# A change to a kernel

A Trainium2 kernel in Tile. Each change is traced through the code before it is run; then its result is given, and at the end why.

## The inputs

From the reference program:

~~~python
kernel_name = 'mk_hybrid_d2_jaxref_r8_0173d2'
~~~

The reference program's inputs, by name, type and shape:

~~~text
L0_attn_a_u: float32 [8, 512, 128]
L0_attn_a_a_params: float32 [64]
L0_attn_a_B_w: float32 [128, 128]
L0_attn_a_C_w: float32 [128, 128]
L0_attn_a_D: float32 [128]
L0_attn_b_Wq: float32 [4, 128, 128]
L0_attn_b_bq: float32 [4, 128]
L0_attn_b_Wk: float32 [4, 128, 128]
L0_attn_b_bk: float32 [4, 128]
L0_attn_b_Wv: float32 [4, 128, 128]
L0_attn_b_bv: float32 [4, 128]
L0_attn_b_Wo: float32 [4, 128, 128]
L0_attn_b_bo: float32 [4, 128]
L0_attn_b_W1: float32 [4, 128, 512]
L0_attn_b_b1: float32 [4, 512]
L0_attn_b_W2: float32 [4, 512, 128]
L0_attn_b_b2: float32 [4, 128]
L0_attn_b_ln1_s: float32 [4, 128]
L0_attn_b_ln1_b: float32 [4, 128]
L0_attn_b_ln2_s: float32 [4, 128]
L0_attn_b_ln2_b: float32 [4, 128]
L0_attn_b_lnf_s: float32 [128]
L0_attn_b_lnf_b: float32 [128]
L0_ffn_W1: float32 [512, 128]
L0_ffn_b1: float32 [512]
L0_ffn_W2: float32 [128, 512]
L0_ffn_b2: float32 [128]
L0_ffn_scale: float32 []
L1_attn_a_ln1_g: float32 [128]
L1_attn_a_ln1_b: float32 [128]
L1_attn_a_Wqkv: float32 [128, 384]
L1_attn_a_bqkv: float32 [384]
L1_attn_a_Wo: float32 [128, 128]
L1_attn_a_bo: float32 [128]
L1_attn_a_ln2_g: float32 [128]
L1_attn_a_ln2_b: float32 [128]
L1_attn_a_W1: float32 [128, 512]
L1_attn_a_b1: float32 [512]
L1_attn_a_W2: float32 [512, 128]
L1_attn_a_b2: float32 [128]
L1_attn_b_up_w: float32 [256, 128]
L1_attn_b_gate_w: float32 [256, 128]
L1_attn_b_conv_w: float32 [256, 4]
L1_attn_b_conv_b: float32 [256]
L1_attn_b_q_w: float32 [64, 256]
L1_attn_b_k_w: float32 [64, 256]
L1_attn_b_g_w: float32 [64, 256]
L1_attn_b_g_b: float32 [64]
L1_attn_b_tau_w: float32 [64, 256]
L1_attn_b_tau_b: float32 [64]
L1_attn_b_ig_w1: float32 [16, 256]
L1_attn_b_ig_w2: float32 [256, 16]
L1_attn_b_ig_b2: float32 [256]
L1_attn_b_residual_weight: float32 [256]
L1_attn_b_norm_weight: float32 [256]
L1_attn_b_down_w: float32 [128, 256]
L1_ffn_norm_scale: float32 [128]
L1_ffn_w_router: float32 [8, 128]
L1_ffn_w_up: float32 [8, 704, 128]
L1_ffn_w_down: float32 [8, 128, 352]
~~~

## The kernel

This version passes the check below. Parts that the changes do not touch are left out, as marked.

~~~python
import math
from contextlib import ExitStack, contextmanager
import numpy as np
import concourse.bass as bass
import concourse.tile as tile
from concourse import mybir
from concourse._compat import with_exitstack
F32 = mybir.dt.float32
I32 = mybir.dt.int32
AF = mybir.ActivationFunctionType
ALU = mybir.AluOpType
AX = mybir.AxisListType
PSUM = bass.MemoryType.PSUM
SYNC = mybir.DependencyInfo(mybir.DependencyClass.Sync, mybir.DependencyReason.DATA)
P = 128
B = 8
# ... lines 17 to 23 stand in the diff
def braid(steps, width=2, lag=4):
    steps, live = iter(steps), []
    more = True
    while more or live:
# ... lines 28 to 32 left out
        for one in list(live):
# ... lines 34 to 36 left out
def pipeline(make, count, ages, side=None, every=0, first=0):
    live = {}
    done = 0
    for now in range(min(ages), count + max(ages)):
        for age in ages:
            n = now - age
            if 0 <= n < count:
                if n not in live:
                    live[n] = make(n)
                next(live[n], None)
            done += 1
            if side is not None and now >= first and done % every == 0:
                next(side, None)
ORDER = mybir.DependencyInfo(mybir.DependencyClass.NoSync, mybir.DependencyReason.DATA)
@contextmanager
def in_program_order(tc, *loose):
    block = tc.nc.cur_bb
    first = len(block.bb.instructions)
    yield
    assert tc.nc.cur_bb is block
    engines = (mybir.EngineType.PE, mybir.EngineType.DVE, mybir.EngineType.Activation, mybir.EngineType.Pool)
    last = {}
    for i in block.bb.instructions[first:]:
        if i.engine in engines:
            group = next((one[i.name] for one in loose if i.name in one), None)
            before = last.setdefault(i.engine, {})
            for other, names in before.items():
                if group is None or other != group:
                    for name in names:
                        tc.add_manual_dep(i, name, ORDER, reason="the order in which it is written")
            if group is None:
                before.clear()
            before.setdefault(group, []).append(i.name)
class Net:
    def __init__(self, ctx, tc, drams, offsets):
        self.tc, self.nc = tc, tc.nc
        self.drams, self.offsets = drams, offsets
        self.const = ctx.enter_context(tc.tile_pool(name="const", bufs=1))
        self.small = ctx.enter_context(tc.tile_pool(name="small", bufs=4))
        self.bufs = {}
        self.turn = 0
        self.x = self.const.tile([P, B * NT, D], F32, name="x")
        self.packs = {}
    @contextmanager
    def working(self):
        with self.tc.tile_pool(name="work", bufs=2, side="right") as self.work:
            yield
    @contextmanager
    def banks(self, **bufs):
        before = self.bufs
        with self.tc.tile_pool(name="psum", bufs=2, space=PSUM, reuse_waits="tile") as self.psum:
            self.bufs = bufs
            yield
        self.bufs = before
    def ps(self, shape, tag="a"):
        tag = tag if tag in self.bufs else "a"
        return self.psum.tile(shape, F32, tag=tag, name=f"ps_{tag}", bufs=self.bufs[tag])
    def load(self, name, pool=None, queue=None, parts=1, rows=None):
        dram = self.drams[name]
        n = dram.shape[1]
        if rows:
            dram = dram.to_broadcast([rows, n])
        t = (pool or self.const).tile([dram.shape[0], n], dram.dtype, name=f"w_{name}")
        step = -(-n // parts)
        for at in range(0, n, step):
            to = min(at + step, n)
            (queue or self.nc.sync).dma_start(t[:, at:to], dram[:, at:to])
        fields = {}
        for key, (at, shape) in self.offsets[name].items():
            v = t[:, at : at + math.prod(shape)]
            if len(shape) == 2:
                v = v.rearrange("p (a b) -> p a b", b=shape[1])
            elif len(shape) == 3:
                v = v.rearrange("p (a b c) -> p a b c", b=shape[1], c=shape[2])
            fields[key] = v
        self.packs[name] = fields
        return fields
    def evac(self, out, in_):
        self.turn += 1
        if self.turn % 2:
            self.nc.scalar.copy(out, in_)
        else:
            self.nc.vector.tensor_copy(out, in_)
    def rsqrt(self, out, in_, n, eps, scale=1.0):
# ... lines 121 to 128 left out
        st = self.small.tile([P, n, 6], F32, name="ln_st")
        mv = self.small.tile([P, n, 2], F32, name="ln_mv")
        rs = self.small.tile([P, n], F32, name="ln_rs")
# ... lines 132 to 136 left out
    def norm_end(self, src, dst, found, split=False):
        nc = self.nc
        mv, rs = found
# ... lines 140 to 152 left out
    def flip(self, src, dst, scale=None, bias=None, tag="b"):
        nc = self.nc
        pt = self.ps([P, NT, P], tag)
        for t in range(NT):
            nc.tensor.transpose(pt[:, t, :], src[:, t, :], self.ident)
        flat = pt.rearrange("p t d -> p (t d)")
# ... lines 159 to 178 left out
    with tc.tile_pool(name="rot", bufs=1) as pool, tc.tile_pool(name="rot_t", bufs=2) as tmp:
# ... lines 180 to 219 left out
        for at in range(0, lv, 4):
# ... lines 221 to 239 left out
        nc.vector.tensor_scalar(dg, k.ident, k.col["D"], None, ALU.mult)
# ... lines 241 to 250 left out
    with tc.tile_pool(name="lora", bufs=2) as pool:
# ... lines 252 to 260 left out
            left = pool.tile([4, 2, D], F32, name="left")
            nc.vector.tensor_scalar(left, pt[:, 0:2, :], k.col["scale"][0:4, :], None, ALU.mult)
# ... lines 263 to 293 left out
        braid((steps(b) for b in range(B)), lag=2)
# ... lines 295 to 302 left out
def mlp_down(k, g, w2):
    nc = k.nc
    py = k.ps([P, NT, D], "c")
    for t in range(NT):
        for c in range(4):
            nc.tensor.matmul(
# ... lines 309 to 321 stand in the diff
    w = k.packs["e"]
    col, row = k.col, k.packs["erow"]
    H, DK, L, WIDTH = 16, 8, 4, 3
    with tc.tile_pool(name="enc1", bufs=1) as one, tc.tile_pool(name="enc", bufs=2) as pool:
# ... lines 326 to 349 left out
                nc.vector.scalar_tensor_tensor(xb, z, math.sqrt(D), w["pos"], ALU.mult, ALU.add)
# ... lines 351 to 395 left out
            nc.vector.tensor_tensor(kv, kv, w["own"], ALU.mult)
            yield
            at = pool.tile([P, NT, D], F32, name="at")
# ... lines 399 to 459 left out
        with in_program_order(tc):
            pipeline(
                steps,
                L * B,
                (2, 0, -1, 3, -2, 1, 0, 2, -1, 4, 1, 0, 2, 1, 0, 2, 1, 0, 3, -2),
            )
# ... lines 466 to 472 stand in the diff
        one = stack.enter_context(tc.tile_pool(name="cau1", bufs=1))
        top = one.tile([P, 2, B], F32, name="top")
        within = stack.enter_context(ExitStack())
        pool = within.enter_context(tc.tile_pool(name="cau", bufs=2))
# ... lines 477 to 482 left out
        made = {}
# ... lines 484 to 599 left out
        def all_rounds():
            run(keyed(0))
            valued(0)
            waiting, after = [], []
            po = None
            for n in range(10 * B + 4):
                b, j = divmod(n, 10)
                if b < B:
# ... lines 608 to 610 left out
                    waiting.append(turn[j] + (scores(b, turn[j][2]),))
                if len(waiting) > 2 or b == B and waiting:
                    of, p, cells, prs = waiting.pop(0)
# ... lines 614 to 673 left out
        else:
# ... lines 675 to 678 left out
            pb = k.ps([P, B])
            nc.tensor.matmul(pb, w["block8"], prod, start=True, stop=True)
            worst = k.small.tile([P, 1], F32, name="worst")
            nc.vector.tensor_reduce(worst, pb, AX.X, ALU.max)
# ... lines 683 to 689 stand in the diff
        yield
        z = pool.tile([P, NT, D], F32, name="z", bufs=3)
        k.norm_end(x, z, found, split=True)
        k.add_bias(z, row["l_bo"])
        yield
        pt = k.ps([P, NT, P], "b")
# ... lines 696 to 702 left out
        found = k.norm_start(z)
# ... lines 704 to 706 left out
        k.norm_end(z, hn, found, split=True)
# ... lines 708 to 719 left out
        py = k.ps([P, NT, D], "c")
# ... lines 721 to 730 left out
def blend(*streams):
    live = [[iter(one), 0, n] for one, n in streams]
    while live:
        one = min(live, key=lambda l: (l[1] + 1) / l[2])
        one[1] += 1
        if next(one[0], live) is live:
            live.remove(one)
def blank_slots(k, groups):
    nc, tc = k.nc, k.tc
    slots = []
    for i, seqs in enumerate(groups):
        n = tiles_of(seqs)
        one = tc.dram_tile([n * P, D + 2], F32, name=f"slots{i}")
# ... lines 744 to 746 left out
class Group:
    def __init__(self, number, first, seqs, slots, given):
        self.number, self.first, self.seqs = number, first, seqs
        self.n = seqs * NT
        self.tiles = tiles_of(seqs)
        self.slots, self.given = slots, given
# ... lines 753 to 769 stand in the diff
        tc = self.k.tc
        if rows:
            tc.declare_no_dep(made.ins, group=rows[0].name, reason="no two of them write the same row")
            tc.add_manual_dep(made.ins, rows[0].name, SYNC, reason="what it overwrites")
        group = rows[0].name if rows else made.ins.name
        tc.add_to_no_dep_group(group, made.ins)
        self.loose[made.ins.name] = group
        rows.append(made.ins)
    def steps(self, b):
# ... lines 779 to 781 left out
        at = (b - g.first) * NT
        st = k.small.tile([P, NT, 6], F32, name="ln_st")
        mv = k.small.tile([P, NT, 2], F32, name="ln_mv")
        v = k.small.tile([P, 2, NT], F32, name="m_v")
        rs = k.small.tile([P, 2, NT], F32, name="m_rs")
# ... lines 787 to 793 left out
        to = g.xn[:, at : at + NT, 0:D]
        up = k.small.tile([P, NT], F32, name="m_up")
# ... lines 796 to 813 left out
        pt = k.ps([P, NT, P], "b")
        for t in range(NT):
            nc.tensor.transpose(pt[:, t, :], to[:, t, :], k.ident)
        xt = self.pool.tile([P, NT, P], F32, name="xnt", bufs=2)
        nc.scalar.activation(xt, pt, AF.Copy, scale=k.col["m_ns"])
        yield
        ps = k.ps([P, NT, self.E], "b")
# ... lines 821 to 824 left out
    def choose(self, g):
        k, nc, pool, E = self.k, self.k.nc, self.pool, self.E
        w = k.packs["m"]
        n, TILES, BIG = g.n, g.tiles, 1.0e30
        i_ = g.number
        r = pool.tile([P, 7, n, E], F32, name="rt")
        s = g.s
        e, key, hot1, s2, hot2, hot, at = (r[:, i] for i in range(7))
# ... lines 833 to 836 left out
        nc.vector.tensor_scalar(g.xn[:, :, D], w["slot"][:, 0:n], float(n * P), None, ALU.add)
# ... lines 838 to 852 left out
        flat = hot.rearrange("p t e -> p (t e)")
        parts = k.ps([P, 2, n, E], "b")
        nc.tensor.matmul(parts[:, 0], w["before"], flat, start=True, stop=True)
        nc.tensor.matmul(parts[:, 1], k.all1, flat, start=True, stop=True)
        by = pool.tile([P, 3, E, n], F32, name="rby")
        num, run, res = (by[:, i] for i in range(3))
# ... lines 859 to 874 left out
        steps = w["iota"][:, None, 0:n].to_broadcast([P, E, n])
# ... lines 876 to 892 left out
        g.pos = pool.tile([P, 2, n], I32, name=f"rpos{i_}")
        for i, one in enumerate((hot1, hot2)):
# ... lines 895 to 897 left out
        nc.vector.tensor_scalar(m[:, 6:8, :], m[:, 6:8, :], float(TILES * P - 1), None, ALU.min)
        nc.vector.tensor_copy(g.pos, m[:, 6:8, :])
        nc.vector.tensor_copy(g.xn[:, :, D + 1], m[:, 6, :])
# ... lines 901 to 907 stand in the diff
            q[0:1, 1, None, :].to_broadcast([1, TILES, E]),
            ALU.is_ge,
        )
        nc.vector.tensor_reduce(ex, own, AX.X, ALU.add)
# ... lines 912 to 918 stand in the diff
        nc.vector.tensor_reduce(m[:, 1, :], e, AX.X, ALU.add)
        nc.vector.reciprocal(m[:, 2, :], m[:, 1, :])
        nc.vector.tensor_tensor(e, e, wide(2), ALU.mult)
        yield
# ... lines 923 to 933 stand in the diff
                    in_=g.xn[:, t, :],
# ... lines 935 to 949 stand in the diff
        TILES, HID, ALL = g.tiles, self.HID, g.n * P
        fours = {}
        class Four:
            pass
        def fetch(f):
            if f * 4 >= TILES:
# ... lines 956 to 963 stand in the diff
        def turned(f):
# ... lines 965 to 967 left out
            m = one.m
# ... lines 969 to 981 stand in the diff
                first[:, 0:m], first[:, 0:m], -float(ALL), one.xr[:, 0:m, D], ALU.mult, ALU.add
            )
            nc.vector.tensor_tensor(one.to[:, 0:m], first[:, 0:m], none[:, 0:m], ALU.add)
        def across(hid):
# ... lines 986 to 1012 stand in the diff
            g.ready.extend(fresh)
            fresh.clear()
            if i < TILES:
# ... lines 1016 to 1025 left out
                pg, pv = k.ps([P, HID]), k.ps([P, HID])
                xt = one.xt[:, j, :]
                nc.tensor.matmul(pg, xt, w["experts"][:, bass.ds(o + HID, HID)], start=True, stop=True)
# ... lines 1029 to 1078 stand in the diff
        for t in range(NT):
            xt = k.x[:, b * NT + t, :]
            for i in range(2):
                at = q * NT + t
                nc.vector.scalar_tensor_tensor(
                    xt, g.got[q][i][:, t, :], g.c[:, i, at : at + 1], xt, ALU.mult, ALU.add
# ... lines 1085 to 1184 stand in the diff
    0.33330005407333374,
    -0.24954558908939362,
# ... lines 1187 to 1193 left out
def gated_steps(k, one, pool):
    nc = k.nc
# ... lines 1196 to 1202 stand in the diff
    first = one.tile([P, RANK], F32, name="first")
# ... lines 1204 to 1210 left out
    ones = one.tile([P, 1], F32, name="ones_col")
# ... lines 1212 to 1219 left out
    rows = [slice(0, 64), slice(64, 128)]
    cw = col["g_cw"]
    def tmp(name, bufs=1):
        return pool.tile([P, S], F32, name=name, bufs=bufs)
    def steps(pair):
        two = [2 * pair, 2 * pair + 1]
# ... lines 1226 to 1233 stand in the diff
        zts = []
        for z in zs:
            pt = k.ps([P, NT, P], "b")
# ... lines 1237 to 1243 left out
        for hb in range(2):
# ... lines 1245 to 1247 left out
                nc.tensor.matmul(px, w["up"][:, c * P : (c + 1) * P], zts[hb], start=True, stop=True)
# ... lines 1249 to 1258 left out
        for hb in range(2):
# ... lines 1260 to 1262 left out
        for hb in range(2):
# ... lines 1264 to 1275 left out
        pg, pt = keyed(2), keyed(3)
        gb = col["g_gb"]
        nc.scalar.activation(tau, pt, AF.Sigmoid, bias=col["g_tb"])
        nc.scalar.activation(v, pg, AF.Identity, bias=gb)
        nc.scalar.activation(r, pg, AF.Relu, bias=gb)
        nc.scalar.activation(u, v, AF.Abs)
# ... lines 1282 to 1288 stand in the diff
                    t = at + j
# ... lines 1290 to 1298 left out
        nc.scalar.activation(u, u, AF.Exp, scale=-1.0)
# ... lines 1300 to 1309 left out
        ke, qe = tmp("ke", 2), tmp("qe", 2)
# ... lines 1311 to 1313 left out
        nc.scalar.activation(qe, pq, AF.Copy, scale=K**-0.5)
# ... lines 1315 to 1324 left out
                nc.tensor.matmul(pn[:, t, i, :], sq[i][:, t * P : (t + 1) * P], w["two"], start=True, stop=True)
# ... lines 1326 to 1328 left out
        nc.scalar.activation(lg, g, AF.Ln, bias=tiny)
        nc.vector.tensor_scalar(nn, pn, 1e-24, None, ALU.max)
        nc.gpsimd.tensor_tensor(rn, nn[:, :, 0, :], k.mhalf[:, 0:1, None].to_broadcast([P, NT, 2]), ALU.pow)
# ... lines 1332 to 1345 stand in the diff
        nc.vector.tensor_tensor(lg, lg, tau, ALU.mult)
        yield
        nc.vector.tensor_tensor(lg, lg, cum, ALU.add)
        last = cum.rearrange("p (c t) -> p c t", t=P)[:, :, P - 1]
        ends = k.small.tile([P, NT], F32, name="g_end")
        edges = k.small.tile([P, NT], F32, name="g_edge")
# ... lines 1352 to 1355 left out
        nc.vector.tensor_scalar(k.bad[:, 2 + 2 * pair : 3 + 2 * pair], most[:, 0:1], BOUND, None, ALU.is_gt)
        nc.scalar.activation(lg, lg, AF.Exp)
# ... lines 1358 to 1364 stand in the diff
                    vts[hb][:, t, :], vts[hb][:, t, :], rn[:, t, hb : hb + 1], px[:, j, :], ALU.mult, ALU.mult
# ... lines 1366 to 1375 left out
        pt = k.ps([P, NT - 1, P], "b")
# ... lines 1377 to 1381 left out
        for hb in range(2):
            acc = pool.tile([P, NT, P], F32, name="acc")
# ... lines 1384 to 1399 stand in the diff
        for hb in range(2):
            sg = pool.tile([P, 2, S], F32, name="sg")
            for c in range(2):
                pg = k.ps([P, S])
# ... lines 1404 to 1407 left out
        for vc in range(2):
            vs = slice(vc * P, (vc + 1) * P)
            pos = [k.ps([P, S]), k.ps([P, S])]
            for c in range(NT):
                at = slice(c * P, (c + 1) * P)
                for hb in range(2):
# ... lines 1414 to 1420 stand in the diff
                nc.vector.tensor_tensor(xg, xg, sgs[hb][:, vc, :], ALU.mult)
            yield
        done = []
        for hb in range(2):
            b, xg, x2 = two[hb], shs[hb], sgs[hb]
            nc.scalar.activation(x2, xg, AF.Square)
            py, pz = k.ps([P, NT, D], "c"), k.ps([P, NT], "b")
# ... lines 1428 to 1439 left out
        for b, py, rs in done:
# ... lines 1441 to 1445 left out
def gated_general(k):
# ... lines 1447 to 1449 left out
    col = k.col
    DI, K, C = 256, 64, 64
    NC = S // C
    with tc.tile_pool(name="gen1", bufs=1) as one, tc.tile_pool(name="gen", bufs=2) as pool:
# ... lines 1454 to 1459 left out
        ones = one.tile([P, 1], F32, name="ones_col")
        nc.gpsimd.memset(ones, 1.0)
        for pair in range(B // 2):
            zts, shs, sgs = [], [], []
            vt = pool.tile([P, NC, DI], F32, name="vt", bufs=1)
# ... lines 1465 to 1475 left out
                    nc.tensor.matmul(px, w["up"][:, c * P : (c + 1) * P], zt, start=True, stop=True)
# ... lines 1477 to 1506 left out
                        nc.tensor.matmul(px[rows, j, :], zts[hb][:, at], w["up"], start=True, stop=True)
# ... lines 1508 to 1523 left out
            def tmp(name):
                return pool.tile([P, S], F32, name=name, bufs=1)
# ... lines 1526 to 1617 left out
            st = pool.tile([P, NC, DI], F32, name="st", bufs=1)
# ... lines 1619 to 1629 left out
            for hb in range(2):
# ... lines 1631 to 1660 left out
                for t in range(NT):
                    xt = k.x[:, b * NT + t, :]
                    nc.vector.scalar_tensor_tensor(xt, py[:, t, :], rs[:, t : t + 1], xt, ALU.mult, ALU.add)
@with_exitstack
def net_kernel(ctx: ExitStack, tc: tile.TileContext, drams, offsets, out):
    nc = tc.nc
    k = Net(ctx, tc, drams, offsets)
    for b in range(B):
        nc.sync.dma_start(k.xb(b), drams["u"][b].rearrange("(t p) d -> p t d", p=P))
    k.ident = k.load("ident", queue=nc.scalar)["ident"]
# ... lines 1671 to 1678 stand in the diff
    nc.gpsimd.memset(k.all1, 1.0)
    k.blank = k.const.tile([P, D + 2], F32, name="blank")
# ... lines 1681 to 1690 left out
    work = ExitStack()
# ... lines 1692 to 1694 left out
    k.load("f", w_f.enter_context(tc.tile_pool(name="w_f", bufs=1, side="right")), nc.scalar)
    k.row = k.load("row", queue=nc.gpsimd, rows=P)
    k.load("erow", p_e, nc.gpsimd, rows=P)
# ... lines 1698 to 1704 stand in the diff
    w_a.close()
    slots = [blank_slots(k, one) for one in GROUPS]
    with k.banks(**usual):
# ... lines 1708 to 1710 left out
    w_e.close()
    late = ctx.enter_context(tc.tile_pool(name="w_m", bufs=1))
# ... lines 1713 to 1718 stand in the diff
        lora_block(k)
    w_f.close()
    nc.sync.dma_start(saved, flat)
# ... lines 1722 to 1732 stand in the diff
        pw = k.ps([1, P])
        nc.tensor.transpose(pw, worst, k.ident)
        flag = k.const.tile([1, 1], F32, name="flag")
# ... lines 1736 to 1739 left out
    with tc.If(large > 0):
        nc.sync.dma_start(flat, saved)
        slots = [blank_slots(k, one) for one in GROUPS]
# ... lines 1743 to 1763 stand in the diff
        self.rows, self.dtype = rows, dtype
        self.parts, self.offsets, self.at = [], {}, 0
    def add(self, name, a):
        a = np.asarray(a)
        assert a.dtype == self.dtype and a.shape[0] <= self.rows, (name, a.dtype, a.shape)
        flat = a.reshape(a.shape[0], -1)
        if a.shape[0] < self.rows:
            flat = np.concatenate([flat, np.zeros((self.rows - a.shape[0], flat.shape[1]), self.dtype)])
        self.parts.append(flat)
        self.offsets[name] = (self.at, tuple(a.shape[1:]))
        self.at += flat.shape[1]
    def array(self):
        return np.ascontiguousarray(np.concatenate(self.parts, axis=1))
# ... lines 1777 to 1789 left out
    half = D // 2
    freq = np.exp(np.arange(half, dtype=f) * f(-math.log(10000.0) / (half - 1))).astype(f)
    pos = ((np.arange(S, dtype=f) + f(1.0))[:, None] * freq[None, :]).astype(f).astype(np.float64)
    pos = np.concatenate([np.sin(pos), np.cos(pos)], axis=-1).astype(f)
# ... lines 1794 to 1821 left out
def _layout(inp):
    c = _constants()
    x = {name: np.asarray(a) for name, a in inp.items()}
    ae, be, fe = (lambda n: x["L0_attn_a_" + n]), (lambda n: x["L0_attn_b_" + n]), (lambda n: x["L0_ffn_" + n])
    la, lb, lf = (lambda n: x["L1_attn_a_" + n]), (lambda n: x["L1_attn_b_" + n]), (lambda n: x["L1_ffn_" + n])
    zeros = lambda *s: np.zeros(s, np.float32)
    ident = Pack(P)
# ... lines 1829 to 1848 left out
    wqkv, bqkv = la("Wqkv"), la("bqkv")
# ... lines 1850 to 1859 left out
    again = Pack(P)
# ... lines 1861 to 1870 left out
    experts = np.concatenate([lf("w_up").transpose(0, 2, 1), down], axis=2)
# ... lines 1872 to 1885 left out
    col = Pack(P)
# ... lines 1887 to 1902 left out
    col.add("g_rw", lb("residual_weight").reshape(2, P).T)
# ... lines 1904 to 1917 stand in the diff
    return arrays, {n: p.offsets for n, p in packs.items()}
def kernel(**inputs):
# ... lines 1920 to 1924 left out
    for name, a in laid.items():
        arrays[f"in_{name}_dram"] = a
        drams[name] = nc.dram_tensor(f"in_{name}_dram", a.shape, mybir.dt.from_np(a.dtype), kind="ExternalInput").ap()
# ... lines 1928 to 1932 left out
~~~

## The check

Each version is built for the chip and then run in the instruction-level simulator with its race detector on. The run must end, and the outputs must be finite and agree with the reference within bounds. A version can fail by a data race, a semaphore race, a deadlock, NaN or inf, wrong values, a read of memory that it has not written, or a refusal by the build. The simulator fills memory that was never written with NaN and refuses most reads of bytes that still belong to an earlier tile. Tile gives a tile its slot at its first write; tiles of one tag take their slots in the order in which the code first writes them, while other ready work may be reordered; a deadlock over slots is found when the kernel is built.

## Change 1, to the kernel above

~~~diff
--- before.py
+++ after.py
@@ -17,7 +17,7 @@
 S = 512
 D = 128
 NT = S // P
-GROUPS = ((3, 5), (4, 4))
+GROUPS = ((4, 4), (2, 4, 2))
 MOST = max(max(g) for g in GROUPS)
 def tiles_of(seqs):
     return (2 * seqs * S + 8 * (P - 1)) // P
@@ -309,13 +309,11 @@
                 py[:, t, :], g[:, c, t * P : (t + 1) * P], w2[:, c, :], start=(c == 0), stop=(c == 3)
             )
     return py
-def project(k, at, w, bias=None, tag="c"):
+def project(k, at, w, tag="c"):
     nc = k.nc
     py = k.ps([P, NT, D], tag)
     for t in range(NT):
-        nc.tensor.matmul(py[:, t, :], at[:, t * P : (t + 1) * P], w, start=True, stop=bias is None)
-        if bias is not None:
-            nc.tensor.matmul(py[:, t, :], k.ones, bias[0:1], start=False, stop=True)
+        nc.tensor.matmul(py[:, t, :], at[:, t * P : (t + 1) * P], w, start=True, stop=True)
     return py
 def encoder_block(k):
     nc, tc = k.nc, k.tc
@@ -466,7 +464,7 @@
 def attention_block(k, o, general=False):
     nc, tc = k.nc, k.tc
     w = k.packs["l"]
-    col, row = k.col, k.row
+    col, row = k.col, k.packs["lrow"]
     H, DK = 16, 8
     BOUND = 60.0
     with ExitStack() as stack:
@@ -683,7 +681,7 @@
             nc.vector.tensor_scalar(k.bad[:, 0:1], worst, BOUND, None, ALU.is_gt)
 def attended_steps(k, o, pool):
     nc = k.nc
-    w, col, row = k.packs["l"], k.col, k.row
+    w, col, row = k.packs["l"], k.col, k.packs["lrow"]
     def steps(b):
         x = k.xb(b)
         found = k.norm_start(x)
@@ -753,17 +751,17 @@
         self.rows, self.back, self.got, self.ready = [], [], {}, []
 class Experts:
     E, HID, ROW = 8, 352, 1088
-    def __init__(self, k, slots, keep, room, out=None):
-        self.k, self.keep, self.pool, self.out = k, keep, room, out
+    def __init__(self, k, name, slots, keep, room, work=None, out=None):
+        self.k, self.name, self.keep, self.pool, self.p3, self.out = k, name, keep, room, work, out
         self.loose = {}
-        self.groups = []
+        self.groups, self.todo = [], []
         first = 0
         for i, (seqs, taken, given) in enumerate(slots):
-            g = Group(i, first, seqs, taken, given)
-            g.xn = room.tile([P, g.n, D + 2], F32, name=f"xn{i}")
-            g.s = room.tile([P, g.n, self.E], F32, name=f"rs{i}")
-            self.groups.append(g)
+            self.groups.append(Group(i, first, seqs, taken, given))
             first += seqs
+        for i, g in enumerate(self.groups):
+            g.xn = room.tile([P, g.n, D + 2], F32, name=f"xn{i % 2}")
+            g.s = room.tile([P, g.n, self.E], F32, name=f"rs{i % 2}")
     def group_of(self, b):
         return next(g for g in self.groups if g.first <= b < g.first + g.seqs)
     def apart(self, rows, made):
@@ -901,7 +899,7 @@
         yield
         own = pool.tile([1, TILES, E], F32, name="rown")
         ex = pool.tile([1, TILES], F32, name="rex")
-        g.off = self.keep.tile([1, TILES], I32, name=f"roff{i_}")
+        g.off = self.keep.tile([1, TILES], I32, name=f"{self.name}_off{i_}")
         nc.vector.tensor_tensor(
             own,
             w["iota"][0:1, 0:TILES, None].to_broadcast([1, TILES, E]),
@@ -912,7 +910,7 @@
         nc.vector.tensor_scalar(ex, ex, float(E - 1), float(self.ROW), ALU.min, ALU.mult)
         nc.vector.tensor_copy(g.off, ex)
         yield
-        g.c = self.keep.tile([P, 2, n], F32, name=f"rc{i_}")
+        g.c = self.keep.tile([P, 2, n], F32, name=f"{self.name}_c{i_}")
         nc.vector.tensor_tensor(e, s, wide(0), ALU.subtract)
         nc.scalar.activation(e, e, AF.Exp)
         yield
@@ -923,11 +921,14 @@
         for i, one in enumerate((hot1, hot2)):
             nc.vector.tensor_tensor(key, one, e, ALU.mult)
             nc.vector.tensor_reduce(g.c[:, i, :], key, AX.X, ALU.add)
-        yield
-    def scatter(self, g):
+        self.todo.extend((g, t, i) for t in range(g.n) for i in range(2))
+        yield
+    def posts(self, many, upto=0):
         nc = self.k.nc
-        for t in range(g.n):
-            for i in range(2):
+        while many and not (upto and all(len(g.back) == g.tiles for g in self.groups[:upto])):
+            given = [g for g in self.groups if g.ready]
+            if self.todo and sum(len(g.ready) for g in given) < 5:
+                g, t, i = self.todo.pop(0)
                 made = nc.gpsimd.indirect_dma_start(
                     out=g.slots,
                     out_offset=bass.IndirectOffsetOnAxis(ap=g.pos[:, i, t : t + 1], axis=0),
@@ -935,15 +936,24 @@
                     in_offset=None,
                 )
                 self.apart(g.rows, made)
-                yield
-    @contextmanager
-    def tiling(self):
-        tc, nc = self.k.tc, self.k.nc
-        with tc.tile_pool(name="moe3", bufs=3, reuse_waits="tile") as self.p3:
-            self.hids = [self.p3.tile([P, 3, P], F32, name=f"hid{i}", bufs=1) for i in range(3)]
-            for one in self.hids:
-                nc.gpsimd.memset(one[:, 2, self.HID - 2 * P :], 0.0)
-            yield
+                many -= 1
+            elif given:
+                g = given[0]
+                yr, to = g.ready.pop(0)
+                made = nc.gpsimd.indirect_dma_start(
+                    out=g.given,
+                    out_offset=bass.IndirectOffsetOnAxis(ap=to, axis=0),
+                    in_=yr,
+                    in_offset=None,
+                )
+                self.apart(g.back, made)
+                many -= 1
+            yield
+    def hidden(self):
+        self.hids = [self.p3.tile([P, 3, P], F32, name=f"hid{i}", bufs=1) for i in range(3)]
+        for one in self.hids:
+            self.k.nc.gpsimd.memset(one[:, 2, self.HID - 2 * P :], 0.0)
+        return self.hids
     def tiles(self, g):
         k, tc, nc, p3 = self.k, self.k.tc, self.k.nc, self.p3
         w = k.packs["m"]
@@ -956,8 +966,9 @@
                 return
             one = fours[f] = Four()
             one.m = min(4, TILES - 4 * f)
-            one.xr = p3.tile([P, 4, D + 2], F32, name="xr")
+            one.xr = p3.tile([P, 4, D + 2], F32, name="xr", bufs=3)
             rows = slice(4 * f * P, (4 * f + one.m) * P)
+            assert len(g.rows) == 2 * g.n
             got = nc.sync.dma_start(one.xr[:, 0 : one.m, :], g.slots[rows].rearrange("(t p) d -> p t d", p=P))
             for row in g.rows:
                 tc.add_manual_dep(got.ins, row.name, SYNC, reason="any of them may write here")
@@ -969,13 +980,14 @@
             pt = k.ps([P, 4, P], "b")
             for j in range(m):
                 nc.tensor.transpose(pt[:, j, :], one.xr[:, j, 0:D], k.ident)
-            one.xt = p3.tile([P, 4, P], F32, name="xt")
+            one.xt = p3.tile([P, 4, P], F32, name="xt", bufs=2)
             nc.scalar.activation(one.xt[:, 0:m, :], pt[:, 0:m, :], AF.Copy, scale=k.col["m_ns"])
-            first = p3.tile([P, 4], F32, name="first")
-            none = p3.tile([P, 4], F32, name="none")
+            first = p3.tile([P, 4], F32, name="first", bufs=2)
+            none = p3.tile([P, 4], F32, name="none", bufs=2)
             held = one.xr[:, 0:m, D + 1]
             slot = w["slot"][:, 4 * f : 4 * f + m]
-            one.to = p3.tile([P, 4], I32, name="to", bufs=10)
+            one.to = p3.tile([P, 4], I32, name="to", bufs=6)
+            one.yr = p3.tile([P, 4, D], F32, name="yr", bufs=4)
             nc.vector.scalar_tensor_tensor(none[:, 0:m], held, 0.0, slot, ALU.is_lt, ALU.mult)
             nc.vector.tensor_tensor(first[:, 0:m], held, slot, ALU.is_equal)
             nc.vector.scalar_tensor_tensor(
@@ -986,27 +998,21 @@
             pt = k.ps([P, 3, P], "b")
             for q in range(3):
                 nc.tensor.transpose(pt[:, q, :], hid[:, q, :], k.ident)
-            gt = p3.tile([P, 3, P], F32, name="gt")
-            k.evac(gt, pt)
+            gt = p3.tile([P, 3, P], F32, name="gt", bufs=2)
+            nc.scalar.copy(gt, pt)
             return gt
         def down(i, o, gt):
             one, j = fours[i // 4], i % 4
-            if j == 0:
-                one.py = k.ps([P, 4, D], "c")
-                one.yr = p3.tile([P, 4, D], F32, name="yr", bufs=10)
+            py = k.ps([P, D], "y")
             for q in range(3):
                 nc.tensor.matmul(
-                    one.py[:, j, :],
-                    gt[:, q, :],
-                    w["experts"][:, bass.ds(o + 2 * HID + q * D, D)],
-                    start=(q == 0),
-                    stop=(q == 2),
+                    py, gt[:, q, :], w["experts"][:, bass.ds(o + 2 * HID + q * D, D)], start=(q == 0), stop=(q == 2)
                 )
-            if j == one.m - 1:
-                nc.scalar.copy(one.yr[:, 0 : one.m, :], one.py[:, 0 : one.m, :])
-                fresh.extend((one.yr[:, q, :], one.to[:, q : q + 1]) for q in range(one.m))
+            nc.scalar.copy(one.yr[:, j, :], py)
+            fresh.append((one.yr[:, j, :], one.to[:, j : j + 1]))
         fetch(0)
         fetch(1)
+        yield
         turned(0)
         made, turning, fresh = [], [], []
         for i in range(TILES + 2):
@@ -1029,50 +1035,40 @@
                 nc.tensor.matmul(pv, xt, w["experts"][:, bass.ds(o, HID)], start=True, stop=True)
                 hid = self.hids[i % len(self.hids)]
                 flat = hid.rearrange("p q d -> p (q d)")[:, 0:HID]
-                nc.scalar.activation(flat, pg, AF.Silu)
+                half = p3.tile([P, HID], F32, name="half", bufs=2)
+                nc.scalar.activation(half, pg, AF.Tanh, scale=0.5)
             if made:
                 n_, o_, hid_ = made.pop()
                 turning.append((n_, o_, across(hid_)))
             if len(turning) > 1 or (i > TILES and turning):
                 down(*turning.pop(0))
             if i < TILES:
-                nc.vector.tensor_tensor(flat, flat, pv, ALU.mult)
+                nc.vector.scalar_tensor_tensor(half, half, 1.0, pg, ALU.add, ALU.mult)
+                nc.vector.scalar_tensor_tensor(flat, half, 0.5, pv, ALU.mult, ALU.mult)
                 made.append((i, o, hid))
                 if j == 1:
                     turned(i // 4 + 1)
-            yield
-        g.ready.extend(fresh)
-    def give(self, g):
-        nc = self.k.nc
-        while len(g.back) < g.tiles:
-            if g.ready:
-                yr, to = g.ready.pop(0)
-                made = nc.gpsimd.indirect_dma_start(
-                    out=g.given,
-                    out_offset=bass.IndirectOffsetOnAxis(ap=to, axis=0),
-                    in_=yr,
-                    in_offset=None,
-                )
-                self.apart(g.back, made)
+            if i > TILES:
+                g.ready.extend(fresh)
             yield
     def combine(self, g):
         k, tc, nc = self.k, self.k.tc, self.k.nc
         ALL = g.n * P
+        assert len(g.back) == g.tiles
         for q in range(g.seqs):
-            two = []
             for i in range(2):
                 y = self.keep.tile([P, NT, D], F32, name="y", bufs=4)
                 at = i * ALL + q * S
                 got = nc.sync.dma_start(y, g.given[at : at + S].rearrange("(t p) d -> p t d", p=P))
                 for row in g.back:
                     tc.add_manual_dep(got.ins, row.name, SYNC, reason="any of them may write here")
-                two.append(y)
-            g.got[q] = two
-            if q == 1:
-                yield
+                g.got.setdefault(q, []).append(y)
+            yield
             if q:
-                yield from self.add(g, q - 1)
-        yield from self.add(g, g.seqs - 1)
+                self.add(g, q - 1)
+            yield
+        self.add(g, g.seqs - 1)
+        yield
     def add(self, g, q):
         k, nc = self.k, self.k.nc
         b = g.first + q
@@ -1085,100 +1081,142 @@
                 )
         if self.out is not None:
             nc.sync.dma_start(self.out[b].rearrange("(t p) d -> p t d", p=P), k.xb(b))
-        yield
 def chain(*streams):
     for one in streams:
         yield from one
 def run(stream):
     for _ in stream:
         pass
+def slow(stream, idle):
+    for _ in stream:
+        for _ in range(idle + 1):
+            yield
 def fast(stream, many):
     while True:
         for _ in range(many):
             if next(stream, stream) is stream:
                 return
         yield
-def slow(stream, idle):
-    for _ in stream:
-        for _ in range(idle + 1):
-            yield
 def idle(many):
     yield from range(many)
-def both_groups(m, first, close):
-    one, two = m.groups
-    turns = one.tiles + 2
-    blend((m.tiles(one), turns), (chain(first, fast(m.scatter(two), 2), m.give(one)), turns))
-    close()
-    turns = two.tiles + 2
-    blend((m.tiles(two), turns), (m.give(two), turns), (chain(idle(turns // 3), m.combine(one)), turns))
-def attended_and_experts(k, o, slots, close):
+def take(stream, many):
+    for _ in range(many):
+        if next(stream, stream) is stream:
+            return
+        yield
+def until(true):
+    while not true():
+        yield
+def whole(stream):
+    for _ in stream:
+        pass
+    yield
+def dealt(*streams):
+    streams = [(iter(stream), set(steps)) for stream, steps in streams]
+    for q in range(1 + max(max(steps) for _, steps in streams)):
+        for stream, steps in streams:
+            if q in steps:
+                next(stream, None)
+        yield
+def turns(g):
+    return g.tiles + 3
+def in_turn(m):
+    streams = [(m.tiles(g), turns(g) - (g.number > 0)) for g in m.groups]
+    def pieces():
+        for i, (stream, n) in enumerate(streams):
+            for at in range(n):
+                if at == n - 3 and i + 1 < len(streams):
+                    next(streams[i + 1][0])
+                next(stream)
+                yield
+    return pieces(), sum(n for _, n in streams)
+def attended_and_experts(k, o, slots, keep, work, banks, close):
     tc = k.tc
-    keep = tc.tile_pool(name="moe", bufs=1, side="right")
-    room = ExitStack()
-    stack = ExitStack()
-    m = Experts(k, slots, stack.enter_context(keep), room.enter_context(tc.tile_pool(name="moe1", bufs=1, side="right")))
-    with tc.tile_pool(name="cau2", bufs=2) as pool:
-        after = attended_steps(k, o, pool)
-        def steps(b):
-            yield from after(b)
-            yield from m.steps(b)
-        with in_program_order(tc, m.loose):
-            first = chain(m.choose(m.groups[0]), slow(m.scatter(m.groups[0]), 1))
-            pipeline(
-                steps,
-                B,
-                (0, 1, -1, 2, 3, -2, 1, -1, 0, 3, 2, 0, 3, 4),
-                side=first,
-                every=1,
-                first=m.groups[0].seqs + 4,
-            )
-            run(first)
-    close()
-    with m.tiling(), in_program_order(tc, m.loose):
-        both_groups(m, fast(m.choose(m.groups[1]), 2), room.close)
-    return m, stack
-def gated_and_experts(k, before, slots, out):
+    with tc.tile_pool(name="moe1", bufs=1, side="right") as room:
+        m = Experts(k, "m", slots, keep, room)
+        one, two = m.groups
+        with tc.tile_pool(name="cau2", bufs=2) as pool, k.banks(**banks["after"]):
+            after = attended_steps(k, o, pool)
+            def steps(b):
+                yield from after(b)
+                yield from m.steps(b)
+            with in_program_order(tc, m.loose):
+                first = chain(m.choose(one), slow(m.posts(2 * one.n), 1))
+                pipeline(
+                    steps,
+                    B,
+                    (0, 1, -1, 2, 3, -2, 1, -1, 0, 3, 2, 0, 3, 4),
+                    side=first,
+                    every=1,
+                    first=one.seqs + 4,
+                )
+                run(first)
+        close()
+        m.p3 = work()
+        m.hidden()
+        with k.banks(**banks["experts"]), in_program_order(tc, m.loose):
+            n = turns(one)
+            posts = m.posts(2 * two.n + one.tiles + two.tiles)
+            blend((m.tiles(one), n), (fast(m.choose(two), 2), n), (chain(idle(3), take(fast(posts, 2), n - 3)), n))
+    return m, posts
+def gated_and_experts(k, before, posts, slots, keep, banks, out):
     tc = k.tc
-    with ExitStack() as stack:
-        room = ExitStack()
-        keep = stack.enter_context(tc.tile_pool(name="moe", bufs=1, side="right"))
-        m = Experts(k, slots, keep, room.enter_context(tc.tile_pool(name="moe1", bufs=1, side="right")), out)
-        one, two = m.groups
+    first, last = before.groups
+    with tc.tile_pool(name="moe1", bufs=1, side="right") as room:
+        m = Experts(k, "n", slots, keep, room, before.p3, out)
+        m.hids = before.hids
+        one, two, three = m.groups
+        tiles, pieces = in_turn(m)
+        own = m.posts(sum(2 * g.n + g.tiles for g in m.groups))
         with tc.tile_pool(name="gla1", bufs=1) as alone, tc.tile_pool(name="gla", bufs=2) as pool:
-            gated = gated_steps(k, alone, pool)
-            def steps(pair):
-                yield from gated(pair)
-                for _ in zip(m.steps(2 * pair), m.steps(2 * pair + 1)):
-                    yield
-            ages = (0, 0, 1, 2, 1, 0, 1, 2, 0, 1, 2, 0, 1, 2, 0, 0, 1, 0, 0, 1, 0, 1, 0, -1, 0, 0, 0, -1, 0)
-            slots_ = len(ages)
-            last = before.groups[1]
-            side = chain(
-                idle(7),
-                before.combine(last),
-                idle((one.seqs // 2 + 1) * slots_ + 15 - 7 - last.seqs - 1),
-                m.choose(one),
-                m.scatter(one),
-            )
-            with in_program_order(tc, before.loose, m.loose):
-                pipeline(steps, B // 2, ages, side=side, every=1)
-                run(side)
-        with m.tiling(), in_program_order(tc, m.loose):
-            both_groups(m, fast(m.choose(two), 2), room.close)
-            run(m.combine(two))
+            with k.banks(**banks["gated"]):
+                gated = gated_steps(k, alone, pool)
+                def steps(pair):
+                    yield from gated(pair)
+                    for _ in zip(m.steps(2 * pair), m.steps(2 * pair + 1)):
+                        yield
+                ages = (0, 0, 1, 2, 1, 0, 1, 2, 0, 1, 2, 0, 1, 2, 0, 0, 1, -1, 0, 0, 1, 0, -1, 1, 0, 0, 0, 0, 0)
+                def at(now, *places):
+                    return [(now + 1) * len(ages) + i for i in places]
+                side = dealt(
+                    (before.tiles(last), at(-1, *range(16), 19, 22, 25, 28) + at(0, *range(0, 29, 2)) + at(1, *range(7))),
+                    (posts, at(-1, *range(29)) + at(0, *range(29)) + at(1, *range(9))),
+                    (whole(posts), at(1, 9)),
+                    (before.combine(first), at(-1, *range(8, 17))),
+                    (before.combine(last), at(1, *range(11, 17), 19, 21, 24)),
+                    (m.choose(one), at(2, *range(14, 27))),
+                    (own, at(2, 27, 28) + at(3, *range(29)) + at(4, *range(29)) + at(5, *range(29), 29, 30, 31)),
+                    (tiles, at(3, *range(16, 29, 2)) + at(4, *range(0, 29, 3)) + at(5, *range(0, 20, 4))),
+                    (m.choose(two), at(4, *range(14, 27))),
+                    (m.choose(three), at(5, *range(14, 27))),
+                )
+                with in_program_order(tc, before.loose, m.loose):
+                    pipeline(steps, B // 2, ages, side=side, every=1)
+                    run(side)
+        with k.banks(**banks["experts"]), in_program_order(tc, m.loose):
+            left = pieces - 22
+            def combined(g):
+                yield from until(lambda: len(g.back) == g.tiles)
+                yield from idle(3)
+                yield from m.combine(g)
+            blend((tiles, left), (take(fast(own, 2), left), left), (chain(*(combined(g) for g in m.groups[:2])), left))
+            run(own)
+            run(m.combine(three))
 def moe_block(k, slots, out=None):
     tc = k.tc
     with ExitStack() as stack:
-        room = ExitStack()
-        keep = stack.enter_context(tc.tile_pool(name="moe", bufs=1, side="right"))
-        m = Experts(k, slots, keep, room.enter_context(tc.tile_pool(name="moe1", bufs=1, side="right")), out)
-        one, two = m.groups
-        with m.tiling(), in_program_order(tc, m.loose):
+        keep, room = (
+            stack.enter_context(tc.tile_pool(name=name, bufs=1, side="right")) for name in ("moe", "moe1")
+        )
+        m = Experts(k, "m", slots, keep, room, stack.enter_context(tc.tile_pool(name="moe3", bufs=1)), out)
+        m.hidden()
+        with in_program_order(tc, m.loose):
             pipeline(m.steps, B, (0, -1, 0, 1))
-            run(m.choose(one))
-            run(m.scatter(one))
-            both_groups(m, m.choose(two), room.close)
-            run(m.combine(two))
+            for g in m.groups:
+                run(m.choose(g))
+                run(m.posts(2 * g.n))
+                blend((m.tiles(g), turns(g)), (m.posts(g.tiles), turns(g)))
+                run(m.combine(g))
 LOG1P = (
     1.0,
     -0.4999990463256836,
@@ -1196,7 +1234,7 @@
     w = k.packs["g"]
     col = k.col
     DI, K, RANK = 256, 64, 16
-    BOUND, LARGE = 60.0, 1e12
+    BOUND, LARGE = 10.0, 1e12
     down = one.tile([P, 2, D], F32, name="down_n")
     for c in range(2):
         nc.scalar.activation(down[:, c, :], w["down"][:, c, :], AF.Copy, scale=col["g_nw"][:, c : c + 1])
@@ -1226,8 +1264,8 @@
         found = [k.norm_start(k.xb(b)) for b in two]
         yield
         zs = []
-        for b, one_ in zip(two, found):
-            z = pool.tile([P, NT, D], F32, name="z")
+        for b, one_, name in zip(two, found, ("u", "r")):
+            z = tmp(name).rearrange("p (t d) -> p t d", d=D)
             k.norm_end(k.xb(b), z, one_, split=True)
             zs.append(z)
         yield
@@ -1282,7 +1320,7 @@
         yield
         vts = []
         for hb in range(2):
-            vt = pool.tile([P, NT, DI], F32, name="vt", bufs=4)
+            vt = pool.tile([P, NT, DI], F32, name="vt")
             for at in range(0, NT, 2):
                 pi = k.ps([P, 2, DI])
                 for j in range(2):
@@ -1332,14 +1370,6 @@
         nc.vector.tensor_reduce(most[:, 0:1], nn, AX.XYZ, ALU.max)
         nc.vector.tensor_scalar(k.bad[:, 1 + 2 * pair : 2 + 2 * pair], most[:, 0:1], LARGE, None, ALU.is_gt)
         yield
-        pvs = []
-        for hb in range(2):
-            for at in range(0, NT, 2):
-                px = k.ps([P, 2, DI])
-                for j in range(2):
-                    t = at + j
-                    nc.tensor.matmul(px[:, j, :], zts[hb][:, t * P : (t + 1) * P], w["up"], start=True, stop=True)
-                pvs.append((hb, at, px))
         nc.vector.tensor_tensor(g, g, tau, ALU.mult)
         nc.vector.tensor_tensor_scan(cum, w["within"], g, 0.0, ALU.mult, ALU.add)
         nc.vector.tensor_tensor(lg, lg, v, ALU.min)
@@ -1358,7 +1388,11 @@
         nc.scalar.activation(cum, cum, AF.Exp, scale=-1.0)
         nc.scalar.activation(edges, ends, AF.Exp, scale=-1.0)
         yield
-        for hb, at, px in pvs:
+        for hb, at in ((hb, at) for hb in range(2) for at in range(0, NT, 2)):
+            px = k.ps([P, 2, DI])
+            for j in range(2):
+                t = at + j
+                nc.tensor.matmul(px[:, j, :], zts[hb][:, t * P : (t + 1) * P], w["up"], start=True, stop=True)
             for j in range(2):
                 t = at + j
                 nc.vector.scalar_tensor_tensor(
@@ -1384,16 +1418,16 @@
             nc.vector.tensor_tensor(acc, pas[hb], seen[:, None, :].to_broadcast([P, NT, P]), ALU.mult)
             accs.append(acc)
         yield
-        st = pool.tile([P, NT, DI], F32, name="st", bufs=1)
+        st = pool.tile([P, NT - 1, DI], F32, name="st", bufs=1)
         for c in range(NT - 1):
             pu = k.ps([P, DI], "c")
             for hb in range(2):
                 nc.tensor.matmul(pu[rows[hb], :], kt[:, c, rows[hb]], vts[hb][:, c, :], start=True, stop=True)
-            add = st[:, 1, :] if c == 0 else pool.tile([P, DI], F32, name="add")
+            add = st[:, 0, :] if c == 0 else pool.tile([P, DI], F32, name="add", bufs=1)
             nc.scalar.activation(add, pu, AF.Copy, scale=edges[:, c : c + 1])
             if c:
                 nc.vector.scalar_tensor_tensor(
-                    st[:, c + 1, :], st[:, c, :], edges[:, c : c + 1], add, ALU.mult, ALU.add
+                    st[:, c, :], st[:, c - 1, :], edges[:, c : c + 1], add, ALU.mult, ALU.add
                 )
         yield
         sgs = []
@@ -1414,7 +1448,7 @@
                     nc.tensor.matmul(pos[hb][:, at], vts[hb][:, c, vs], accs[hb][:, c, :], start=True, stop=(c == 0))
                 for hb in range(2):
                     if c:
-                        nc.tensor.matmul(pos[hb][:, at], st[rows[hb], c, vs], qe[rows[hb], at], start=False, stop=True)
+                        nc.tensor.matmul(pos[hb][:, at], st[rows[hb], c - 1, vs], qe[rows[hb], at], start=False, stop=True)
             for hb in range(2):
                 xg = shs[hb][:, vc, :]
                 nc.vector.scalar_tensor_tensor(xg, xg, col["g_rw"][:, vc : vc + 1], pos[hb], ALU.mult, ALU.add)
@@ -1671,8 +1705,6 @@
     k.col = k.load("col", queue=nc.scalar)
     k.mhalf = k.const.tile([P, 8], F32, name="mhalf")
     nc.gpsimd.memset(k.mhalf, -0.5)
-    k.ones = k.const.tile([1, P], F32, name="ones_row")
-    nc.gpsimd.memset(k.ones, 1.0)
     k.lnf = k.const.tile([P, 2, D], F32, name="lnf")
     nc.gpsimd.dma_start(k.lnf.rearrange("p a d -> p (a d)"), drams["lnf"].to_broadcast([P, 2 * D]))
     k.all1 = k.const.tile([P, P], F32, name="all1")
@@ -1698,7 +1730,7 @@
     k.load("e", p_e, parts=2)
     usual = dict(a=4, b=2, c=2)
     scores = dict(a=1, s=3, o=1)
-    expert = dict(a=3, b=2, c=3)
+    banks = dict(after=dict(a=3, b=2, c=3), experts=dict(a=3, b=2, y=3), gated=usual)
     flat = k.x.rearrange("p t d -> p (t d)")
     with k.banks(**usual):
         rotate_block(k)
@@ -1713,6 +1745,7 @@
     own = ExitStack()
     p_l = own.enter_context(tc.tile_pool(name="w_l", bufs=1))
     k.load("l", p_l, parts=2)
+    k.load("lrow", p_l, rows=P)
     k.load("m", late, parts=2)
     o = p_l.tile([P, B * NT, D], F32, name="o")
     with k.banks(**usual):
@@ -1722,11 +1755,12 @@
     with k.banks(**scores):
         attention_block(k, o)
     work.close()
-    with k.banks(**expert):
-        m, rest = attended_and_experts(k, o, slots[0], own.close)
-    with k.banks(**usual):
-        gated_and_experts(k, m, slots[1], out)
-    rest.close()
+    with ExitStack() as rest:
+        keep = rest.enter_context(tc.tile_pool(name="moe", bufs=1, side="right"))
+        def tiling():
+            return rest.enter_context(tc.tile_pool(name="moe3", bufs=1, reuse_waits="tile"))
+        m, posts = attended_and_experts(k, o, slots[0], keep, tiling, banks, own.close)
+        gated_and_experts(k, m, posts, slots[1], keep, banks, out)
     with k.banks(**usual):
         worst = k.small.tile([P, 1], F32, name="worst")
         nc.vector.tensor_reduce(worst, k.bad, AX.X, ALU.max)
@@ -1743,21 +1777,25 @@
         again = ExitStack()
         pool = again.enter_context(tc.tile_pool(name="w_again", bufs=1))
         k.load("l", pool)
+        k.load("lrow", pool, rows=P)
         k.load("s", pool)
         o = pool.tile([P, B * NT, D], F32, name="o")
         with k.banks(**scores), k.working():
             attention_block(k, o, general=True)
-        with k.banks(**expert):
-            m, rest = attended_and_experts(k, o, slots[0], again.close)
-            with in_program_order(tc, m.loose):
-                run(m.combine(m.groups[1]))
-        rest.close()
+        with k.banks(**banks["after"]):
+            with tc.tile_pool(name="cau2", bufs=2) as pool:
+                steps = attended_steps(k, o, pool)
+                for b in range(B):
+                    run(steps(b))
+            again.close()
+        with k.banks(**banks["experts"]):
+            moe_block(k, slots[0])
         with tc.tile_pool(name="w_again", bufs=1) as pool:
             k.load("i", pool)
             k.load("s", pool)
             with k.banks(**usual), k.working():
                 gated_general(k)
-        with k.banks(**expert):
+        with k.banks(**banks["experts"]):
             moe_block(k, slots[1], out)
 class Pack:
     def __init__(self, rows, dtype=np.float32):
@@ -1904,14 +1942,15 @@
     col.add("g_nw", lb("norm_weight").reshape(2, P).T)
     row = Pack(1)
     row.add("f_b2", fe("b2")[None])
-    row.add("l_bv", bqkv[None, 2 * D :])
-    row.add("l_bo", la("bo")[None])
-    row.add("l_b2", la("b2")[None])
+    lrow = Pack(1)
+    lrow.add("l_bv", bqkv[None, 2 * D :])
+    lrow.add("l_bo", la("bo")[None])
+    lrow.add("l_b2", la("b2")[None])
     erow = Pack(1)
     erow.add("bkv", np.concatenate([be("bk"), be("bv")], axis=1)[None])
     erow.add("bo", be("bo")[None])
     erow.add("b2", be("b2")[None])
-    packs = dict(erow=erow, s=again, ident=ident, a=a, f=f, e=e, l=l, m=m, g=g, i=i, col=col, row=row)
+    packs = dict(erow=erow, s=again, ident=ident, a=a, f=f, e=e, l=l, m=m, g=g, i=i, col=col, row=row, lrow=lrow)
     arrays = {n: p.array() for n, p in packs.items()}
     arrays["u"] = np.ascontiguousarray(ae("u"))
     arrays["lnf"] = np.ascontiguousarray(np.concatenate([be("lnf_s"), be("lnf_b")])[None])
~~~

### Trace

1. The hunks in order.
- `GROUPS` becomes `((4, 4), (2, 4, 2))`, which sets group sizes, slots and tile counts.
- `project` loses its bias. The `l_*` rows move to a new pack `lrow`. `k.ones` goes.
- `Experts` gets `name`, `todo` and `work`, and tags `xn{i % 2}` and `rs{i % 2}`. `scatter` and `give` become `posts`; `tiling` becomes `hidden`.
- `tiles`: new `bufs`, one PSUM tile `py` of tag `y` per expert tile, Silu replaced by Tanh, and an extra first `yield`.
- `combine` and `add` have new yields and an assert.
- `dealt`, `in_turn`, `take` and others are new, and both drivers are rewritten.
- `gated_steps`: `z` lives in `u` and `r`, `vt` has 2 buffers, `st` is one chunk shorter, `px` matmuls move, `BOUND` is 10.
- `net_kernel`: bank dictionaries, pools, `lrow` loads, fallback path. `_layout`: pack `lrow`.

2. Counts. `tiles_of(4)` = (4096+1016)//128 = 39 and `tiles_of(2)` = 3064//128 = 23. `tiles` yields once after `fetch(1)`, then in `range(TILES + 2)`, so TILES + 3 times, which agrees with `turns`. For 39 tiles that is 42. The schedule for `before.tiles(last)` has 16 + 4 + 15 + 7 = 42 places. For `tiles` it has 7 + 10 + 5 = 22, which matches `left = pieces - 22`. These counts agree.

3. Does `assert len(g.rows) == 2 * g.n` hold for the first block? Group one has n = 16. `posts(2 * one.n)` issues 32 scatters and `run(first)` finishes them before `tiles(one)`. Group two's 32 are issued in the blend: 39 turns of two steps give 78 steps, against 32 scatters and up to 39 gives, with a few steps lost before `choose(two)` ends. While fewer than five gives are ready, scatters go first. `tiles(two)` starts only in the gated phase, so this assert looks satisfied.

4. PSUM. `experts=dict(a=3, b=2, y=3)` is 8 banks, as is `after`, and `usual` is 4 + 2 + 2 = 8. A tile [P, HID] takes 352·4 = 1408 bytes and [P, D] takes 512, so each fits one 2 KiB bank. Under `usual`, tag `y` is absent and `ps` falls back to `a`. Each `y` tile holds one group, q = 0 to 2 with `start` on the first, so no second group opens in its bank. Closed.

5. Operands. `scalar_tensor_tensor(half, half, 1.0, pg, ...)` has one PSUM input, and so does the one with `pv`. The Trainium skill's PSUM page allows at most one PSUM tensor input on VectorE. Algebra: (tanh(g/2)+1)·g·0.5·v equals silu(g)·v. Closed. The shortened `st` writes indices 0, 1, 2 and the reader uses `c - 1` for c = 1, 2, 3, so each is written first.

6. `lrow` is loaded with `rows=P` before `attention_block` and again in the fallback, and the printed readers take `k.packs["lrow"]`. Uses of `k.ones` or `project(bias=...)` in omitted lines cannot be judged.

7. The gated schedule. `at(now, i)` returns `(now + 1) * len(ages) + i`, with 29 ages. Thus step 0 of `dealt` stands for now = -1, place 0. Does `pipeline` call the side stream from now = -1? It loops over `range(min(ages), count + max(ages))`, here -1 to 5, but advances the side only under `now >= first`. The call is `pipeline(steps, B // 2, ages, side=side, every=1)`, so `first` is 0. At now = -1 the test is -1 >= 0, false at all 29 places. The first `next(side)` comes at now = 0, place 0. Every entry therefore executes 29 places later than `at` names it.

8. Is the old alignment a count that contradicts this? The old code put `m.choose(one)` at (4//2+1)·29 + 15 = 102 side steps for a four-sequence group. Counted from now = 0, that is now = 3, place 15. Pair 1's last age-2 slot is at now = 3, place 13. So the old count starts at now = 0, consistent with step 7.

9. Does the delay matter? Age -1 stands at indices 17 and 22. At now = -1, n = now - age = 0, so pair 0 takes its first step at place 17. That step is `found = [k.norm_start(k.xb(b)) for b in two]`, reading x of sequences 0 and 1. The second, at place 22, runs `k.norm_end(k.xb(b), z, one_, split=True)`, reading x again.

10. Who adds the first expert block into those rows? `add` does, through `before.combine(first)`, since the first block's group one holds sequences 0 to 3. Its entry is `at(-1, *range(8, 17))`: nine places, 8 to 16, ending just before 17. A four-sequence `combine` needs nine steps (two per q, plus the last add). By step 7 these steps really run at now = 0, places 8 to 16. Outside the `tc.If` branch no other caller combines group one: `attended_and_experts` no longer does. So pair 0's norm is written in the program before the add to its input.

11. Could Tile put it right? It derives dependencies from the order in which accesses are written, so the add becomes a write after the read. Pair 0 therefore deterministically normalizes x without the expert contribution. The accesses are ordered, so this is no race, and x holds finite earlier values.

12. Pair 1 starts at now = 0, place 17, after the delayed `combine(first)`, so it is right. `combine(last)` is listed at `at(1, *range(11, 17), 19, 21, 24)`, really now = 2. Pair 2 starts at now = 1, place 17, so sequences 4 and 5 are stale too. Pair 3 starts at now = 2, place 17. The sixth step, at place 16, has just added sequence 5; sequences 6 and 7 are added at places 21 and 24, after its first norm step. So `norm_start` reads them stale too, while the second step at 22 sees only sequence 6 added. Pairs 0, 2 and 3 are affected.

13. Does the delay also cause a slot cycle? Second-block groups 0 and 2 share `xn0`. Group 0's scatters, 16 of them, start at real now = 3, place 27 if `choose` ends as scheduled, and end at now = 4, place 13. Pair 3 writes group 2's `xn` in `m.steps`, which `moe_block` paces with four slots, so around its last steps near now = 5. The scatters are written earlier. No cycle is shown.

14. `z` in `tmp("u")` and `tmp("r")`, one buffer each: pair p+1 writes at now = p, place 22, after 12 steps of pair p. Whether pair p's last reads of `u` and `r` precede that lies partly in omitted lines. A slot deadlock is possible, not shown. The SBUF total cannot be formed.

15. Weighing: the certain fault on every schedule is step 10, the side stream starting one round late, so the gated block reads x before the first expert block is added for several sequences. Both asserts in `combine` hold, since order inside `dealt` is kept, so the build should complete unless step 14's slot question bites. The forecast is finite but wrong outputs.

Verdict before the run: it gives wrong values (chance of passing: 5 in 100).

### Result

The version deadlocked.

~~~text
DeadlockException: Deadlock detected!
Tile xn0_34158 (needed by I-34426, InstTensorScalarPtr from kernel.py::804) is waiting for a slot of tag 'xn0' (without tag= or offset=, a tile's tag is its name) of pool 'moe1' (bufs=1); all of that tag's slots are held by xn0_34154.
If the tiles on a line above must be live at the same time, raise bufs= for their tag or give some of them another tag.
  line 1968, in kernel: with tile.TileContext(nc) as tc:
~~~

## Trying a fix

The message says that `xn0_34158`, first written by I-34426 at line 804, waits for the one `xn0` slot, held by `xn0_34154`. Tags `xn{i % 2}` give groups 0 and 2 of `(2, 4, 2)` one slot. Only 268 numbers separate tile and writer, so the place is likely the fallback's `moe_block`, not the gated schedule. There `pipeline(m.steps, B, (0, -1, 0, 1))` writes sequences 6 and 7 into group 2's `xn` before `m.choose` and `m.posts` use group 0's: a cycle set off by the shared tags. Steps must run per group; keeping the tags preserves the saved space. The schedule slip of steps 7 and 10 is separate and is mended too: `dealt` counts from now = -1, so `pipeline` needs `first=-1`.

~~~diff
--- before.py
+++ after.py
@@ -1192,5 +1192,5 @@
                 )
                 with in_program_order(tc, before.loose, m.loose):
-                    pipeline(steps, B // 2, ages, side=side, every=1)
+                    pipeline(steps, B // 2, ages, side=side, every=1, first=-1)
                     run(side)
         with k.banks(**banks["experts"]), in_program_order(tc, m.loose):
@@ -1212,6 +1212,6 @@
         m.hidden()
         with in_program_order(tc, m.loose):
-            pipeline(m.steps, B, (0, -1, 0, 1))
             for g in m.groups:
+                pipeline(lambda q: m.steps(g.first + q), g.seqs, (0, -1, 0, 1))
                 run(m.choose(g))
                 run(m.posts(2 * g.n))
~~~

In `moe_block`, group 0's choice and scatters now precede group 2's first write, so `xn0` can be released. With `first=-1`, `combine(first)` ends at now = -1, place 16, before pair 0 reads x at place 17; `choose(one)` follows pair 0's last step at now = 2, place 13. The new interleaving could expose a PSUM slot cycle, or left-out lines may need more steps than 29. The matching counts make passing more likely than not. Chance of passing: 77 in 100.

The patched version passed the check.

The run confirms that the patch as a whole passes; the patched version was not run on a chip. The `moe_block` hunk cures the slot cycle, for `rs0` as well as `xn0`, and gives up doing a later group's steps before an earlier group's tiles. Both hunks ran together, so the need for `first=-1` is not proven. Naming `moe_block` rests on the gap of 268: in `gated_and_experts` the 39 turns of `before.tiles(last)`, with eight printed matmuls and transposes each, would alone put more instructions between the tile and its writer. Placing pair 0's last step leaned on left-out lines.

## Why change 1 failed

Tile releases a tile only after all its accessors, and `in_program_order` keeps later instructions of each of the four compute engines behind its earlier ones, apart from the scatters it is told are loose among themselves. With one slot, the later tile's first write waits for every use of the earlier tile. A use that must itself come after that write, by its engine's order or by a dependency, closes a cycle. In `moe_block`, `choose` and the scatters of group 0 were written after group 2's steps and were held behind them. The kernel before the change used `f"xn{i}"`, one tag per group, which protected the loop over all 8 sequences in `moe_block`.

On a chip. The build stops while the instructions are being ordered, so no program exists and nothing reaches a chip.

The trace in hindsight. Step 13 went wrong. It asked about a slot cycle on `xn0`, but answered only with the schedule of `gated_and_experts`, and its phrase that `moe_block` paces `m.steps` there is false: that driver paces its own. No step walked `moe_block`, which is called with `slots[1]`, three groups. Carrying step 1's `xn{i % 2}` to every user of `Experts` would have shown the cycle.

Steps 7 to 12 predicted certain wrong values from `now >= first`. The build stopped before any value was computed, and the patched version changes that start together with `moe_block`, so no run shown tests the prediction. Step 11 also left out the `tc.If` branch, which may redo the work.

Step 15 speaks of both asserts in `combine`; `combine` has one, and the other is in `tiles`. Its forecast that the build should complete unless step 14's question bites was wrong too. Step 1 gives `add` new yields, but the diff takes its only yield away, and it speaks of both drivers where `moe_block`, a third, is rewritten as well.

To carry over. When a change lets tiles share the slots of a tag, walk every driver that uses them, fallback included. Check that no read or write of the tile whose slot is needed has to come after the first write of the tile that waits for it, by engine order or by a dependency.
